# A change to a kernel

A Trainium2 kernel in raw Bass. Each change is traced through the code before it is run; then its result is given, and at the end why.

## The inputs

From the reference program:

~~~python
kernel_name = 'mk_decoder_postln_d1_seqx_r8_4ce92a'
~~~

The reference program's inputs, by name, type and shape:

~~~text
x: float32 [16, 64, 256]
ctx_512: float32 [16, 64, 64]
L0_attn_slope_rate: float32 [16, 1, 1]
L0_attn_w_qkv: float32 [256, 6144]
L0_attn_w_gate: float32 [256, 2048]
L0_attn_w_out: float32 [2048, 256]
L0_attn_rms_weight: float32 [2048]
L0_xattn_Wc: float32 [256, 256]
L0_xattn_bc: float32 [256]
L0_ffn_Wg: float32 [8, 256]
L0_ffn_w1: float32 [8, 704, 256]
L0_ffn_w3: float32 [8, 704, 256]
L0_ffn_w2: float32 [8, 256, 704]
~~~

## The kernel

This version passes the check below. Parts that the changes do not touch are left out, as marked.

~~~python
from contextlib import ExitStack
import concourse.bass as bass
import concourse.mybir as mybir
from concourse.alu_op_type import AluOpType as ALU
ACT = mybir.ActivationFunctionType
F32 = mybir.dt.float32
F32R = mybir.dt.float32r
I32 = mybir.dt.int32
U32 = mybir.dt.uint32
AX_X = mybir.AxisListType.X
P = 128
BATCHES, SEQ, HID = 16, 64, 256
T = BATCHES * SEQ
KT = HID // P
TT = T // P
H, D = 16, 128
HALF = 512
TH = HALF // P
PAIRS = H // 2
STEPS = 2 * H
GROUPS, HD = 4, 16
XH = GROUPS * 4
CTX = GROUPS * HD
VW = 2 * HD + 2
ROWS = 32
NR = P // ROWS
E, INTER = 8, 704
ITILES = -(-INTER // P)
HB = INTER // 2
ITAIL = INTER - (ITILES - 1) * P
# ... lines 31 to 36 left out
def decoder_layer(nc, d):
    with ExitStack() as ctx:
        def sb(name, shape, dt=F32):
            return ctx.enter_context(nc.sbuf_tensor(name, shape, dt))
        def psum(name):
            return ctx.enter_context(nc.psum_tensor(name, [P, 512], F32))
        def sem(name):
            return ctx.enter_context(nc.semaphore(name))
        acc = sb("acc", [P, TT, HID])
        rms_w = sb("rms_w", [P, H])
        slope = sb("slope", [P, H])
        ident = sb("ident", [P, P])
        ones = sb("ones", [P, P])
# ... lines 50 to 55 stand in the diff
        v_all = sb("v_all", [P, BATCHES, GROUPS, VW])
        wc = sb("wc", [P, KT, HID])
        wg = sb("wg", [P, KT, E])
        bc = sb("bc", [P, HID])
        st1 = sb("st1", [P, TT, 6])
        mv1 = sb("mv1", [P, TT, 2])
        rs1 = sb("rs1", [P, TT])
        z2 = [sb(f"z2_{i}", [P, HID]) for i in range(2)]
        st2 = sb("st2", [P, TT, 6])
        mv2 = sb("mv2", [P, TT, 2])
        rs2 = sb("rs2", [P, TT])
        x1T = [sb(f"x1T_{i}", [P, KT, P]) for i in range(2)]
        prob = [sb(f"prob{i}", [P, XH, SEQ]) for i in range(2)]
        pmax = sb("pmax", [P, XH])
        prec = sb("prec", [P, XH])
        probT = [sb(f"probT{i}", [P, 4, P]) for i in range(2)]
        xo = sb("xo", [P, HID])
        xoT = sb("xoT", [P, KT, P])
        x2T = sb("x2T", [P, KT, P])
        ms = sb("ms", [P, TT])
# ... lines 76 to 89 stand in the diff
        lower = sb("lower", [P, TT])
        upper = sb("upper", [P, TT])
        ratio = sb("ratio", [P, TT])
        w_best = [sb(f"w_best{i}", [P, TT]) for i in range(2)]
        w_part = sb("w_part", [P, 4, TT])
        weight = [sb(f"weight{i}", [P, TT]) for i in range(2)]
        counts = sb("counts", [P, E])
# ... lines 97 to 121 left out
        def early(name, shape, dt=F32):
            return region.enter_context(nc.sbuf_tensor(name, shape, dt))
# ... lines 124 to 163 left out
        sc_all = ctx.enter_context(nc.psum_tensor("ps_qkgv", [P, NR, 512], F32))
        ps_q, ps_k, ps_g, ps_v = (sc_all[:, r, :] for r in range(NR))
        ps_s, ps_o, ps_y0, ps_y1 = (psum(n) for n in ("ps_s", "ps_o", "ps_y0", "ps_y1"))
# ... lines 167 to 192 left out
        s_ya = [sem(f"y{i}_added") for i in range(2)]
        s_out = sem("out_stored")
        s_const, s_cm = sem("constants_made"), sem("constants_filled")
        s_zt, s_xz, s_rc = sem("zero_tile"), sem("x_sorted_zeroed"), sem("routing_constants")
        s_xr = sem("x_rows_loaded")
        s_kz, s_vz = sem("k_zeroed"), sem("v_zeroed")
# ... lines 199 to 207 stand in the diff
        s_pr = sem("sum_inverse")
# ... lines 209 to 217 stand in the diff
        s_seen = sem("stores_seen")
        s_row, s_tab = sem("row_table"), sem("tile_tables")
        s_w13, s_w2 = sem("w13_loaded"), sem("w2_loaded")
        s_xt = [sem(f"tile_loaded{i}") for i in range(2)]
# ... lines 222 to 228 left out
        s_ga = [[sem(f"gathered{k}_{t}") for t in range(TT)] for k in range(2)]
        s_c1, s_c2, s_c3, s_c4 = sem("added_first"), sem("added_second"), sem("bn3"), sem("mv3")
        s_e3, s_r3, s_x3 = sem("eps3"), sem("rstd3"), sem("x3_ready")
        ps_sc = [sc_all[:, r, :] for r in range(NR)]
# ... lines 233 to 239 stand in the diff
            last = eng.value_load(steps[0:1, 0:1], min_val=MIN_TILES - 6, max_val=MAX_TILES - 5) + 3
            even = eng.value_load(steps[0:1, 1:2], min_val=0, max_val=1)
            stage(-1, 1, False, True, False)
            stage(0, 0, True, True, False)
# ... lines 244 to 261 left out
        def _(sp):
# ... lines 263 to 282 left out
            for hh in range(2):
                sp.dma_start(ctx_rows[hh * SEQ:(hh + 1) * SEQ, :, :],
                             d["ctx"].rearrange("(b t) d -> t b d", t=SEQ)).then_inc(s_cl, 16)
            sp.wait_ge(s_zt, 1)
            sp.dma_start(sq_acc[:, :].rearrange("p (c n) -> p c n", n=HID),
                         zero[:, None, :].to_broadcast([P, T // HID, HID])).then_inc(s_zero, 16)
            sp.dma_start(acc[:, :, :], zero[:, None, :].to_broadcast([P, TT, HID])).then_inc(s_zero, 16)
            sp.dma_start(k_all[:, :, :, :].rearrange("p b f n -> p b (f n)"),
                         zero[:, None, :].to_broadcast([P, BATCHES, 2 * P])).then_inc(s_kz, 16)
            v_flat = v_all[:, :, :, :].rearrange("p b g n -> p (b g n)")
            sp.dma_start(v_flat.rearrange("p (c n) -> p c n", n=P),
                         zero[:, None, 0:P].to_broadcast([P, BATCHES * GROUPS * VW // P, P])).then_inc(s_vz, 16)
            with sp.Fori(1, PAIRS) as i:
                load_pair(i, False)
            sp.dma_start(x_rows[:, :, :], d["x"].rearrange("(t p) n -> p t n", p=P)).then_inc(s_xr, 16)
# ... lines 298 to 337 left out
        def _(act):
            act.dma_start(slope[:, :], d["slope"].to_broadcast([P, H])).then_inc(s_slope, 16)
            act.wait_ge(s_arg, 1)
            nc.scalar.activation(decay[:, :, :], decay[:, :, :], ACT.Exp, scale=-1.0).then_inc(s_exp, 1)
            act.wait_ge(s_wa[0], 16)
            nc.scalar.activation(wa_h[0][:, :, :, :], wa_raw[0][:, :, :, :], ACT.Copy).then_inc(s_ah, 1)
# ... lines 344 to 353 left out
            def high(s):
                a, c = s // 2, s % 2
                nc.scalar.activation(go_h[a][:, c * HALF:(c + 1) * HALF], go[s % 2][:, :], ACT.Copy).then_inc(s_gh, 1)
            def step(it, s, first):
# ... lines 358 to 369 left out
                if not (first and s == 0):
# ... lines 371 to 373 left out
                    nc.scalar.activation(o_sq[1 - par][:, :], ps_o[:, :], ACT.Square).then_inc(s_sq, 1)
                    high((s - 1) % 4)
                act.wait_ge(s_pg, n + 1)
                nc.scalar.activation(tg[par][:, :], ps_g[:, :], ACT.Tanh, scale=0.5).then_inc(s_g, 1)
# ... lines 378 to 381 left out
            for hh in range(2):
                rows = slice(hh * SEQ, (hh + 1) * SEQ)
                nc.scalar.activation(v_all[rows, :, :, hh * HD:(hh + 1) * HD],
                                     ctx_rows[rows, :, :].rearrange("p b (g d) -> p b g d", g=GROUPS),
                                     ACT.Copy).then_inc(s_va, 1)
            with act.Fori(1, PAIRS) as it:
# ... lines 388 to 391 left out
            nc.scalar.activation(o_sq[(STEPS - 1) % 2][:, :], ps_o[:, :], ACT.Square).then_inc(s_sq, 1)
            high(3)
            def exponentials(q, f):
                act.wait_ge(s_sub, 2 * q + f + 1)
                heads = prob[q % 2][:, f * XH // 2:(f + 1) * XH // 2, :]
# ... lines 397 to 403 stand in the diff
                        act.wait_ge(s_sc, p + 2)
                    nc.scalar.activation(x1T[(p + 3) % 2][:, :, :].rearrange("p k t -> p (k t)"),
                                         ps_o[:, 0:HID], ACT.Copy, scale=HD ** -0.5).then_inc(s_x1T, 1)
                if has(p - 1):
                    act.wait_ge(s_x2t, p)
                    if p >= 2:
# ... lines 410 to 432 stand in the diff
            def row_at(i):
                return act.value_load(one(row, i), min_val=0, max_val=E * T - P)
            first_rows = [row_at(i) for i in range(2)]
            act.wait_ge(s_scat, 2 * TT * 16)
# ... lines 437 to 473 left out
        def _(pool):
            nc.gpsimd.iota(dist[:, :], pattern=[[1, P]], base=0, channel_multiplier=-1,
                           allow_small_or_imprecise_dtypes=True).then_inc(s_dist, 1)
            nc.gpsimd.memset(visible[:, :], 1.0).then_inc(s_vis, 1)
            pool.wait_ge(s_vis, 1)
            nc.gpsimd.affine_select(out=visible[:, :], in_=visible[:, :], compare_op=ALU.is_ge, fill=0.0,
                                    base=0, pattern=[[1, P]], channel_multiplier=-1).then_inc(s_vis, 1)
            pool.wait_ge(s_vis, 2)
            nc.gpsimd.memset(visible[0:SEQ, SEQ:P], 0.0).then_inc(s_vis, 1)
            pool.wait_ge(s_dist, 1)
            pool.wait_ge(s_vis, 3)
            nc.gpsimd.tensor_tensor(dist[:, :], dist[:, :], visible[:, :], ALU.mult).then_inc(s_dist, 1)
            nc.gpsimd.memset(zero[:, :], 0.0).then_inc(s_zt, 1)
            nc.gpsimd.iota(numbers[:, :], pattern=[[1, TABLE]], base=0, channel_multiplier=0,
# ... lines 488 to 494 stand in the diff
            nc.gpsimd.memset(eps_ln[:, :], EPS_LN).then_inc(s_const, 1)
            pool.wait_ge(s_cm, 2)
            nc.gpsimd.affine_select(out=ident[:, :], in_=ident[:, :], compare_op=ALU.not_equal, fill=1.0,
                                    base=0, pattern=[[-1, P]], channel_multiplier=1).then_inc(s_const, 1)
            nc.gpsimd.affine_select(out=before[:, :], in_=ones[:, :], compare_op=ALU.is_gt, fill=0.0,
                                    base=0, pattern=[[1, P]], channel_multiplier=-1).then_inc(s_const, 1)
            pool.wait_ge(s_vz, 16)
            for hh in range(2):
                nc.gpsimd.memset(v_all[hh * SEQ:(hh + 1) * SEQ, :, :, 2 * HD + hh:2 * HD + hh + 1], 1.0
# ... lines 504 to 506 left out
            def add_squares(n, s):
                c = s % 2
                half = sq_acc[:, c * HALF:(c + 1) * HALF]
# ... lines 510 to 512 left out
                nc.gpsimd.tensor_tensor(half, half, o_sq[s % 2][:, :], ALU.add).then_inc(s_sqa, 1)
            for s in range(4):
                add_squares(s, s)
            with pool.Fori(1, PAIRS) as it:
                for s in range(4):
                    add_squares(4 * it + s, s)
            def inv_root(out, var, eps_ready, done, count, eps):
                if eps is not None:
                    nc.gpsimd.tensor_tensor(var, var, eps, ALU.add).then_inc(eps_ready, 1)
                    pool.wait_ge(eps_ready, count)
                nc.gpsimd.tensor_tensor(out, var, mhalf[:, 0:out.shape[1]], ALU.pow).then_inc(done, 1)
            pool.wait_ge(s_const, 4)
            pool.wait_ge(s_ms, 1)
            for ts in (slice(0, 1), slice(1, TT)):
# ... lines 527 to 542 stand in the diff
                for k in range(2):
# ... lines 544 to 565 stand in the diff
                                        ).then_inc(s_ga[k][t], 16)
            def stored(counts, nth):
                n = [pool.value_load(counts[0:1, par:par + 1], min_val=0, max_val=16 * MAX_TILES)
# ... lines 569 to 571 left out
                nc.gpsimd.tensor_tensor(seen[:, nth - 1:nth], ones[:, 0:1], ones[:, 0:1], ALU.add).then_inc(s_seen, 1)
                pool.wait_ge(s_seen, nth)
            pool.wait_ge(s_tab, 1)
            nc.gpsimd.tensor_tensor(seen[:, 0:1], ones[:, 0:1], ones[:, 0:1], ALU.add).then_inc(s_seen, 1)
            pool.wait_ge(s_ordered, 1)
# ... lines 577 to 582 left out
            for half in range(2):
                ts = slice(half * TT // 2, (half + 1) * TT // 2)
                pool.wait_ge(s_c4, (half + 1) * TT // 2)
                inv_root(rs3[:, ts], mv3[:, ts, 1], s_e3, s_r3, half + 1, eps_ln[:, :].to_broadcast([P, TT // 2]))
        @block.vector
        def _(dve):
# ... lines 589 to 591 left out
            nc.vector.tensor_tensor(decay[:, :, :], dist[:, None, :].to_broadcast([P, H, P]),
                                    slope[:, :, None].to_broadcast([P, H, P]), ALU.mult).then_inc(s_arg, 1)
            def split_x(c, base):
# ... lines 595 to 597 left out
                dve.wait_ge(s_hi, base)
                nc.vector.tensor_tensor(xl[:, :, toks], x_raw[:, :, toks], xh[:, :, toks],
                                        ALU.subtract).then_inc(s_xs[c], 1)
            def split_a(i, a, base):
                dve.wait_ge(s_wa[a], 16 * i + 16)
                nc.vector.tensor_copy(wa_h[a][:, :, :, :], wa_raw[a][:, :, :, :]).then_inc(s_hi, 1)
                dve.wait_ge(s_hi, base)
                nc.vector.tensor_tensor(wa_l[a][:, :, :, :], wa_raw[a][:, :, :, :], wa_h[a][:, :, :, :],
                                        ALU.subtract).then_inc(s_wasp[a], 1)
            def split_v(i, base):
# ... lines 608 to 610 left out
                dve.wait_ge(s_hi, base)
                nc.vector.tensor_tensor(wv_l[:, :, :], raw, wv_h[:, :, :], ALU.subtract).then_inc(s_wvsp, 1)
            split_x(0, 1)
            dve.wait_ge(s_ah, 1)
            nc.vector.tensor_tensor(wa_l[0][:, :, :, :], wa_raw[0][:, :, :, :], wa_h[0][:, :, :, :],
                                    ALU.subtract).then_inc(s_wasp[0], 1)
            dve.wait_ge(s_ah, 2)
            nc.vector.tensor_tensor(wv_l[:, :, :], wv_raw[:, :, :, :].rearrange("p k a e -> p k (a e)"),
                                    wv_h[:, :, :], ALU.subtract).then_inc(s_wvsp, 1)
            split_x(1, 2)
            dve.wait_ge(s_exp, 1)
            nc.vector.tensor_tensor(decay[:, :, :], decay[:, :, :],
                                    visible[:, None, :].to_broadcast([P, H, P]), ALU.mult).then_inc(s_decay, 1)
# ... lines 624 to 670 left out
            def scale_out(it):
                dve.wait_ge(s_wo, 16 * it + 16)
                for a in range(2):
                    r = rms_w[:, 2 * it + a:2 * it + a + 1] if isinstance(it, int) \
                        else rms_w[:, bass.ds(2 * it + a, 1)]
                    ins = nc.vector.tensor_scalar(wo_s[:, a, :], wo_raw[:, a, :], r, 0.5, ALU.mult, ALU.mult)
                ins.then_inc(s_wos, 1)
# ... lines 678 to 680 left out
                nc.vector.tensor_tensor(wo_l[:, :, :], wo_s[:, :, :], wo_h[:, :, :], ALU.subtract).then_inc(s_wosp, 1)
# ... lines 682 to 702 left out
            add_out(PAIRS - 1, 0)
            dve.wait_ge(s_pms, 1)
            nc.vector.tensor_scalar(ms[:, :], ps_q[:, 0:TT], 1.0 / (H * D), EPS_RMS, ALU.mult, ALU.add
                                    ).then_inc(s_ms, 1)
            add_out(PAIRS - 1, 1)
            dve.wait_ge(s_xr, 16)
            dve.wait_ge(s_va, 2)
            dve.wait_ge(s_kl, 16 * 16)
            dve.wait_ge(s_rms, 1)
            for b in range(2):
# ... lines 713 to 734 stand in the diff
                    if p >= 1:
                        dve.wait_ge(s_xo, p)
                    nc.vector.reciprocal(prec[:, :].rearrange("p (j h) -> p j h", h=2), got[:, :, 2 * HD:VW]
                                         ).then_inc(s_pr, 1)
                    dve.wait_ge(s_pr, p + 1)
                    if p >= 1:
                        dve.wait_ge(s_xot, p)
                    tt(xo[:, :].rearrange("p (j h d) -> p j h d", h=2, d=HD),
# ... lines 743 to 754 stand in the diff
                    for f in range(2):
                        tt(prob[q % 2][:, 8 * f:8 * f + 8, :].rearrange("p (r h) t -> p r h t", r=NR),
                           sc_all[:, :, f * P:(f + 1) * P].rearrange("p r (h t) -> p r h t", h=2),
                           pmax[:, :].rearrange("p (r f h) -> p r f h", r=NR, f=2)[:, :, f, :, None]
                           .to_broadcast([P, NR, 2, SEQ]), ALU.subtract).then_inc(s_sub, 1)
                if has(p + 4):
# ... lines 761 to 763 left out
                    nc.vector.scalar_tensor_tensor(out=acc[:, q, :], in0=acc[:, q, :], scalar=rms_r[:, q:q + 1],
                                                   in1=x_rows[:, q, :], op0=ALU.mult, op1=ALU.add).then_inc(s_z1, 1)
                    dve.wait_ge(s_z1, q + 1)
# ... lines 767 to 797 stand in the diff
                ins.then_inc(s_r, 1)
                dve.wait_ge(s_r, made[0])
# ... lines 800 to 806 stand in the diff
            table_step(tred(tiles_of[:, :], more[:, :, :], AX_X, ALU.add))
            src = tiles_of
            for i, hop in enumerate((1, 2, 4)):
                dst = run[i % 2]
                nc.vector.tensor_copy(dst[:, 0:hop], src[:, 0:hop])
                table_step(tt(dst[:, hop:], src[:, hop:], src[:, 0:E - hop], ALU.add))
                src = dst
            end = src
            table_step(tt(past[:, :, :], end[:, None, 0:E - 1].to_broadcast([P, NT, E - 1]),
                          numbers[:, :, None].to_broadcast([P, NT, E - 1]), ALU.is_le))
            table_step(ts1(skip[:, :], tiles_of[:, 0:E - 1], -float(P), float(T), ALU.mult, ALU.add))
# ... lines 818 to 827 left out
            ts1(steps[:, 1:2], parity_f[:, :], 1.0, None, ALU.add).then_inc(s_row, 1)
            table_step(tred(expert[:, :], past[:, :, :], AX_X, ALU.add))
            table_step(ts1(wrap[:, :], expert[:, :], float(SLOTS), -float(SLOTS), ALU.is_ge, ALU.mult))
            tt(place[:, :], expert[:, :], wrap[:, :], ALU.add)
            ts1(need[:, :], expert[:, :], 16.0, 16.0, ALU.mult, ALU.add)
            nc.vector.tensor_copy(which[:, :], expert[:, :])
            table_step(ts1(halves_of[:, 1, :], numbers[:, 0:MIN_TILES], 2.0, end[:, E - 2:E - 1],
                           ALU.mult, ALU.is_lt))
            table_step(tred(pairs_f[:, 1:2], halves_of[:, 1, :], AX_X, ALU.add))
            ts1(stores_lo[:, 0:1], pairs_f[:, 1:2], 16.0, None, ALU.mult)
            tt(w_part[:, 0, 0:1], end[:, E - 2:E - 1], pairs_f[:, 1:2], ALU.subtract)
            table_step(tt(w_part[:, 1, 0:1], end[:, E - 1:E], pairs_f[:, 0:1], ALU.subtract))
            ts1(stores_lo[:, 1:2], w_part[:, 0, 0:1], 16.0, None, ALU.mult)
# ... lines 841 to 855 stand in the diff
            weight_step(ts1(w_best[0][:, :], ratio[:, :], 1.0, None, ALU.add))
            weight_step(nc.vector.reciprocal(w_best[0][:, :], w_best[0][:, :]))
            weight_step(tt(w_best[1][:, :], w_best[0][:, :], ratio[:, :], ALU.mult))
            tt(w_part[:, 0, :], w_best[0][:, :], lower[:, :], ALU.mult)
            tt(w_part[:, 1, :], w_best[1][:, :], upper[:, :], ALU.mult)
            tt(w_part[:, 2, :], w_best[0][:, :], upper[:, :], ALU.mult)
            weight_step(tt(w_part[:, 3, :], w_best[1][:, :], lower[:, :], ALU.mult))
            tt(weight[0][:, :], w_part[:, 0, :], w_part[:, 1, :], ALU.add)
            weight_step(tt(weight[1][:, :], w_part[:, 2, :], w_part[:, 3, :], ALU.add))
            nc.vector.memset(counts[:, :], 0.0).then_inc(s_h[1], 1)
            def expert_stage(i, par, h, t, y):
                if h:
                    for c in range(2):
# ... lines 869 to 871 left out
                        tt(hid[:, c * HB:(c + 1) * HB], act_h[:, c * HB:(c + 1) * HB],
                           sc_all[:, 2 * c + 1, 0:HB], ALU.mult).then_inc(s_hm[c], 1)
                if y:
# ... lines 875 to 877 left out
                    nc.vector.tensor_copy(y_rows[1 - par][:, :], ps_x[:, 0:HID]).then_inc(s_yr, 1)
                if h:
# ... lines 880 to 883 left out
                    nc.vector.tensor_copy(hidT[par][0:ITAIL, 5, :], ps_o[0:ITAIL, P:2 * P]).then_inc(s_hT[1], 1)
            expert_steps(dve, expert_stage)
            for t in range(TT):
                dve.wait_ge(s_ga[0][t], 16)
                nc.vector.scalar_tensor_tensor(out=acc[:, t, :], in0=y_got[0][:, t, :], scalar=weight[0][:, t:t + 1],
                                               in1=x2[:, t, :], op0=ALU.mult, op1=ALU.add).then_inc(s_c1, 1)
            for t in range(TT):
                dve.wait_ge(s_ga[1][t], 16)
                dve.wait_ge(s_c1, t + 1)
                nc.vector.scalar_tensor_tensor(out=acc[:, t, :], in0=y_got[1][:, t, :], scalar=weight[1][:, t:t + 1],
                                               in1=acc[:, t, :], op0=ALU.mult, op1=ALU.add).then_inc(s_c2, 1)
                dve.wait_ge(s_c2, t + 1)
                nc.vector.bn_stats(st3[:, t, :], acc[:, t, :]).then_inc(s_c3, 1)
                dve.wait_ge(s_c3, t + 1)
                nc.vector.bn_aggr(mv3[:, t, :], st3[:, t, :]).then_inc(s_c4, 1)
            for half in range(2):
                dve.wait_ge(s_r3, half + 1)
                for u in range(half * TT // 2, (half + 1) * TT // 2):
                    ts1(acc[:, u, :], acc[:, u, :], mv3[:, u, 0:1], rs3[:, u:u + 1],
                        ALU.subtract, ALU.mult).then_inc(s_x3, 1)
        @block.tensor
        def _(pe):
            mm = nc.tensor.matmul
            def keep_busy(n, out, by, moving):
                for _ in range(n):
                    mm(out, by, moving, start=True, stop=True)
            def project(bank, a, which, c, done, first=False):
# ... lines 911 to 914 left out
                for i, (w, x, k) in enumerate(passes):
# ... lines 916 to 923 left out
                    ins = mm(bank[:, :], w[:, k, which, :], x[:, k, toks],
                             start=(i == 0), stop=(i == len(passes) - 1))
                ins.then_inc(done, 1)
            def values(n_v, c, part):
# ... lines 928 to 930 left out
                for j in range(2):
                    t0 = c * HALF + (2 * part + j) * P
                    for i, (x, w, k) in enumerate(passes):
                        ins = mm(ps_v[:, 2 * j * D:2 * (j + 1) * D], x[:, k, t0:t0 + P], w[:, k, :],
                                 start=(i == 0), stop=(i == len(passes) - 1))
                ins.then_inc(s_pv, 1)
            def scores(m, par):
# ... lines 938 to 941 left out
                for j in range(TH):
                    t = slice(j * P, (j + 1) * P)
                    ins = mm(ps_s[:, t], kT[par][:, t], qT[par][:, t], start=True, stop=True)
                ins.then_inc(s_s, 1)
            def attend(m, s, it_of):
# ... lines 947 to 951 left out
                for j in range(TH):
                    t = slice(j * P, (j + 1) * P)
                    ins = mm(ps_o[:, t], v_sb[c][:, j, a, :], pT[s % 2][:, t], start=True, stop=True)
                ins.then_inc(s_o, 1)
            def out_product(i, c):
                pe.wait_ge(s_gl, 4 * i + 3 + c)
                pe.wait_ge(s_wosp, i + 1)
                for b in range(2):
                    if not (isinstance(i, int) and i == 0 and c == 0):
                        pe.wait_ge(s_ya[b], 2 * i + c)
                    for t in range(2):
# ... lines 963 to 965 left out
                        for n, (g, w, a) in enumerate(passes):
                            ins = mm(ps_y[b][:, t * HID:(t + 1) * HID], g[:, t0:t0 + P], w[:, a, :],
                                     start=(n == 0), stop=(n == len(passes) - 1))
                    ins.then_inc(s_y[b], 1)
# ... lines 970 to 1009 left out
            keep_busy(6, ps_q[:, 0:HID], ones[:, :], wc[:, 0, :])
            pe.wait_ge(s_sqa, STEPS)
            for t in range(TT):
                ins = mm(ps_q[:, t:t + 1], sq_acc[:, t * P:(t + 1) * P], ones[:, 0:1], start=True, stop=True)
            ins.then_inc(s_pms, 1)
            out_product(PAIRS - 1, 1)
            pe.wait_ge(s_sq, STEPS)
            pe.wait_ge(s_ya[0], 2 * PAIRS)
            keep_busy(4, ps_s[:, 0:HID], ones[:, :], wc[:, 0, :])
            def turn(bank, src, done, n=KT):
                for k in range(n):
# ... lines 1021 to 1039 stand in the diff
                    if q == 0:
                        pe.wait_ge(s_ms, 1)
                    else:
                        pe.wait_ge(s_sub, 2 * q)
                    for f in range(2):
                        for b in range(2):
                            for r in range(NR):
                                rows = slice(r * ROWS, (r + 1) * ROWS)
                                cols = slice(b * SEQ, (b + 1) * SEQ)
# ... lines 1049 to 1116 stand in the diff
                return (pe.value_load(one(need, i), min_val=16, max_val=16 * E),
                        pe.value_load(one(place, i), min_val=0, max_val=SLOTS - 1))
            first_weights = weights_of(0)
            def expert_stage(i, par, h, t, y):
                nxt = 1 - par
                if h:
# ... lines 1123 to 1125 left out
                    for c in range(2):
                        if later(i, 1):
                            pe.wait_ge(s_hm[c], i)
                        for g in range(2):
                            for k in range(KT):
                                col = g * INTER + c * HB
                                ins = mm(sc_all[:, 2 * c + g, 0:HB], xtT[par][:, k, :],
                                         w13[:, bass.ds(at, 1), k, col:col + HB].rearrange("p a n -> p (a n)"),
                                         start=(k == 0), stop=(k == KT - 1))
                        ins.then_inc(s_h[c], 1)
# ... lines 1136 to 1140 left out
                if y:
# ... lines 1142 to 1148 left out
                    for k in range(ITILES):
                        rows = P if k < ITILES - 1 else ITAIL
                        ins = mm(ps_x[:, 0:HID], hidT[nxt][0:rows, k, :],
                                 w2[0:rows, bass.ds(at1, 1), k, :].rearrange("p a n -> p (a n)"),
                                 start=(k == 0), stop=(k == ITILES - 1))
                    ins.then_inc(s_yd, 1)
                if h:
# ... lines 1156 to 1160 left out
                    for k in range(ITILES):
                        rows = P if k < ITILES - 1 else ITAIL
                        bank, col = (ps_s, k) if k < 4 else (ps_o, k - 4)
                        ins = nc.tensor.transpose(bank[0:rows, col * P:(col + 1) * P], hid[:, k * P:k * P + rows],
                                                  ident[:, :])
                    ins.then_inc(s_ht, 1)
# ... lines 1167 to 1204 left out
~~~

## The check

Each version is built for the chip and then run in the instruction-level simulator with its race detector on. The run must end, and the outputs must be finite and agree with the reference within bounds. A version can fail by a data race, a semaphore race, a deadlock, NaN or inf, wrong values, a read of memory that it has not written, or a refusal by the build. The simulator fills memory that was never written with NaN and refuses most reads of bytes that still belong to an earlier tile. The race detector takes semaphore waits and drains, with what follows from them, as order. Queue order serves between TensorE's matmuls and transposes, except in the row-tile case below; on another engine it does not order a compute instruction's write after an earlier compute instruction's read, whatever the distance. It also counts as data races, when nothing orders them, two engines on one PSUM bank and 32-partition quadrant, reads included; two matmuls from different row tiles of one tiling mode into one bank and quadrant; and two Pool instructions in which different Q7 cores both read or both write the same 16 partitions, the cores being counted from each operand's start partition. A wait on an engine's compute instruction covers its earlier compute instructions. Most reads of SBUF or PSUM bytes last written under another tensor's name are refused, padding included.

## Change 1, to the kernel above

~~~diff
--- before.py
+++ after.py
@@ -50,6 +50,8 @@
         before = sb("before", [P, P])
         mhalf = sb("mhalf", [P, TT])
         eps_ln = sb("eps_ln", [P, 1])
+        off1 = sb("off1", [P, TT])
+        off2 = sb("off2", [P, TT])
         x_rows = sb("x_rows", [P, TT, HID])
         x2 = sb("x2", [P, TT, HID])
         k_all = sb("k_all", [P, BATCHES, 2, P])
@@ -76,14 +78,12 @@
         zero = sb("zero", [P, HID])
         numbers = sb("numbers", [P, TABLE])
         base = sb("base", [P, E])
-        logit = sb("logit", [P, TT, E])
         best = sb("best", [P, TT, E])
         best_at = sb("best_at", [P, TT, E], U32)
         chosen = sb("chosen", [P, TT, 2])
         pick = sb("pick", [P, TT, 2, E])
-        both = sb("both", [P, TT, E])
-        sofar = sb("sofar", [P, TT + 1, E])
-        pos = sb("pos", [P, TT, E])
+        sofar = sb("sofar", [P, TT + 1, 2, E])
+        slot_f = sb("slot_f", [P, TT, 2])
         pos_of = sb("pos_of", [P, TT, 2, E])
         slot_of = sb("slot_of", [P, TT, 2], U32)
         slot = [sb(f"slot{i}", [P, TT], U32) for i in range(2)]
@@ -199,9 +199,9 @@
         s_kl, s_cl, s_wl = sem("k_loaded"), sem("ctx_loaded"), sem("cross_weights_loaded")
         s_va = sem("v_arranged")
         s_pms, s_ms, s_rms = sem("squares_summed"), sem("mean_square"), sem("rms_ready")
-        s_z1, s_b1, s_m1, s_e1, s_r1 = sem("z1"), sem("bn1"), sem("mv1"), sem("eps1"), sem("rstd1")
+        s_z1, s_b1, s_m1, s_e1, s_r1 = sem("z1"), sem("bn1"), sem("mv1"), sem("eps_and_root1"), sem("off1_ready")
         s_x1, s_x1b = sem("x1_ready"), sem("x1_plus_bias")
-        s_z2, s_b2, s_m2, s_e2, s_r2 = sem("z2"), sem("bn2"), sem("mv2"), sem("eps2"), sem("rstd2")
+        s_z2, s_b2, s_m2, s_e2, s_r2 = sem("z2"), sem("bn2"), sem("mv2"), sem("eps_and_root2"), sem("off2_ready")
         s_x2 = sem("x2_ready")
         s_x1t, s_x1T = sem("x1_turned"), sem("x1T_ready")
         s_sc, s_mx, s_sub, s_pe = sem("cross_scores"), sem("row_max"), sem("max_off"), sem("exp_done")
@@ -209,9 +209,9 @@
         s_pt, s_pT = [sem(f"prob_turned{i}") for i in range(2)], [sem(f"probT_ready{i}") for i in range(2)]
         s_pvx, s_xo = sem("cross_values"), sem("xo_ready")
         s_xot, s_xoT, s_wcd = sem("xo_turned"), sem("xoT_ready"), sem("wc_done")
-        s_x2t, s_x2T, s_rt, s_lg = sem("x2_turned"), sem("x2T_ready"), sem("router_done"), sem("logits_ready")
+        s_x2t, s_x2T, s_rt = sem("x2_turned"), sem("x2T_ready"), sem("router_done")
         s_sort, s_at, s_ch, s_pk2 = sem("logits_sorted"), sem("places_found"), sem("choice_numbers"), sem("choice_made")
-        s_both, s_cnt, s_pos, s_po2 = sem("choices_added"), sem("rows_counted"), sem("position_ready"), sem("slots_found")
+        s_both, s_cnt, s_pos = sem("choices_added"), sem("rows_counted"), sem("slot_found")
         s_slots, s_scat, s_ordered = sem("slots_ready"), sem("rows_scattered"), sem("slots_ordered")
         s_tot, s_r, s_w = sem("totals_counted"), sem("table_step"), sem("weight_step")
         s_dif, s_rexp = sem("logit_difference"), sem("ratio_ready")
@@ -233,7 +233,7 @@
         ps_pt = [ps_s, ps_o]
         ps_x1, ps_x = ps_y0, ps_y1
         block = ctx.enter_context(nc.Block())
-        CROSS_STEPS = range(-4, TT + 2)
+        CROSS_STEPS = range(-4, TT + 3)
         def has(p):
             return 0 <= p < TT
         def expert_steps(eng, stage):
@@ -397,7 +397,36 @@
                 ins = nc.scalar.activation(heads, heads, ACT.Exp)
                 if f == 1:
                     ins.then_inc(s_pe, 1)
+            def prob_copy(q, b):
+                act.wait_ge(s_pt[b], q + 1)
+                if q >= 1:
+                    act.wait_ge(s_pvx, q)
+                nc.scalar.activation(probT[b][:, :, :].rearrange("p j t -> p (j t)"),
+                                     ps_pt[b][:, :], ACT.Copy).then_inc(s_pT[b], 1)
             for p in CROSS_STEPS:
+                if has(p + 1):
+                    prob_copy(p + 1, 0)
+                if has(p):
+                    act.wait_ge(s_xot, p + 1)
+                    if p >= 1:
+                        act.wait_ge(s_wcd, p)
+                    nc.scalar.activation(xoT[:, :, :].rearrange("p k t -> p (k t)"),
+                                         ps_x[:, 0:HID], ACT.Copy).then_inc(s_xoT, 1)
+                if has(p + 1):
+                    prob_copy(p + 1, 1)
+                if has(p + 3):
+                    q = p + 3
+                    act.wait_ge(s_r1, q + 1)
+                    nc.scalar.activation(x_rows[:, q, :], acc[:, q, :], ACT.Identity, bias=off1[:, q:q + 1],
+                                         scale=rs1[:, q:q + 1]).then_inc(s_x1, 1)
+                if has(p - 1):
+                    q = p - 1
+                    act.wait_ge(s_r2, q + 1)
+                    nc.scalar.activation(x2[:, q, :], z2[q % 2][:, :], ACT.Identity, bias=off2[:, q:q + 1],
+                                         scale=rs2[:, q:q + 1]).then_inc(s_x2, 1)
+                if has(p + 2):
+                    for f in range(2):
+                        exponentials(p + 2, f)
                 if has(p + 3):
                     act.wait_ge(s_x1t, p + 4)
                     if p + 2 >= 1:
@@ -410,23 +439,6 @@
                         act.wait_ge(s_rt, p - 1)
                     nc.scalar.activation(x2T[:, :, :].rearrange("p k t -> p (k t)"),
                                          ps_s[:, 0:HID], ACT.Copy).then_inc(s_x2T, 1)
-                if has(p):
-                    act.wait_ge(s_xot, p + 1)
-                    if p >= 1:
-                        act.wait_ge(s_wcd, p)
-                    nc.scalar.activation(xoT[:, :, :].rearrange("p k t -> p (k t)"),
-                                         ps_x[:, 0:HID], ACT.Copy).then_inc(s_xoT, 1)
-                if has(p + 2):
-                    exponentials(p + 2, 0)
-                if has(p + 1):
-                    for b in range(2):
-                        act.wait_ge(s_pt[b], p + 2)
-                        if p >= 0:
-                            act.wait_ge(s_pvx, p + 1)
-                        nc.scalar.activation(probT[b][:, :, :].rearrange("p j t -> p (j t)"),
-                                             ps_pt[b][:, :], ACT.Copy).then_inc(s_pT[b], 1)
-                if has(p + 2):
-                    exponentials(p + 2, 1)
             act.wait_ge(s_row, 1)
             def load_tile(r, par):
                 act.dma_start(xt_rows[par][:, :], x_sorted[bass.ds(r, P), :]).then_inc(s_xt[par], 16)
@@ -488,7 +500,9 @@
                            allow_small_or_imprecise_dtypes=True).then_inc(s_rc, 1)
             nc.gpsimd.iota(base[:, :], pattern=[[T, E]], base=0, channel_multiplier=0,
                            allow_small_or_imprecise_dtypes=True).then_inc(s_rc, 1)
-            nc.gpsimd.memset(sofar[:, 0, :], 0.0).then_inc(s_rc, 1)
+            nc.gpsimd.memset(sofar[:, 0, 1, :], 0.0).then_inc(s_rc, 1)
+            nc.gpsimd.iota(sofar[:, 0, 0, :], pattern=[[T // P, E]], base=0, channel_multiplier=0,
+                           allow_small_or_imprecise_dtypes=True).then_inc(s_rc, 1)
             nc.gpsimd.memset(ident[:, :], 0.0).then_inc(s_cm, 1)
             nc.gpsimd.memset(ones[:, :], 1.0).then_inc(s_cm, 1)
             nc.gpsimd.memset(mhalf[:, :], -0.5).then_inc(s_const, 1)
@@ -527,16 +541,8 @@
                 inv_root(rms_r[:, ts], ms[:, ts], None, s_rms, 1, None)
             pool.wait_ge(s_wl, 48)
             def scatter(q):
-                pool.wait_ge(s_pos, q + 1)
-                nc.gpsimd.tensor_tensor(pos_of[:, q, :, :], pick[:, q, :, :],
-                                        pos[:, q, None, :].to_broadcast([P, 2, E]), ALU.mult
-                                        ).then_inc(s_po2, 1)
-                for n, half in enumerate((4, 2, 1)):
-                    pool.wait_ge(s_po2, 4 * q + n + 1)
-                    nc.gpsimd.tensor_tensor(pos_of[:, q, :, 0:half], pos_of[:, q, :, 0:half],
-                                            pos_of[:, q, :, half:2 * half], ALU.add).then_inc(s_po2, 1)
-                pool.wait_ge(s_po2, 4 * q + 4)
-                nc.gpsimd.tensor_copy(slot_of[:, q, :], pos_of[:, q, :, 0]).then_inc(s_slots, 1)
+                pool.wait_ge(s_pos, 2 * q + 2)
+                nc.gpsimd.tensor_copy(slot_of[:, q, :], slot_f[:, q, :]).then_inc(s_slots, 1)
                 pool.wait_ge(s_slots, q + 1)
                 if q == 0:
                     pool.wait_ge(s_xz, 32)
@@ -544,22 +550,26 @@
                     pool.indirect_dma_start(
                         out=x_sorted, out_offset=bass.IndirectOffsetOnAxis(ap=slot_of[:, q, k:k + 1], axis=0),
                         in_=x2[:, q, :], in_offset=None).then_inc(s_scat, 16)
+            def root_and_offset(q, mv, rs, off, eps_and_root, done):
+                inv_root(rs[:, q:q + 1], mv[:, q, 1:2], eps_and_root, eps_and_root, 2 * q + 1, eps_ln[:, :])
+                pool.wait_ge(eps_and_root, 2 * q + 2)
+                nc.gpsimd.tensor_scalar(off[:, q:q + 1], mv[:, q, 0:1], rs[:, q:q + 1], -1.0, ALU.mult, ALU.mult
+                                        ).then_inc(done, 1)
             for p in CROSS_STEPS:
                 if has(p + 3):
                     q = p + 3
                     pool.wait_ge(s_x1, q + 1)
                     nc.gpsimd.tensor_tensor(acc[:, q, :], x_rows[:, q, :], bc[:, :], ALU.add).then_inc(s_x1b, 1)
-                if p == TT - 1:
-                    scatter(p - 2)
+                if has(p - 3) and p < TT:
+                    scatter(p - 3)
                 if has(p + 4):
-                    q = p + 4
-                    pool.wait_ge(s_m1, q + 1)
-                    inv_root(rs1[:, q:q + 1], mv1[:, q, 1:2], s_e1, s_r1, q + 1, eps_ln[:, :])
+                    pool.wait_ge(s_m1, p + 5)
+                    root_and_offset(p + 4, mv1, rs1, off1, s_e1, s_r1)
                 if has(p):
                     pool.wait_ge(s_m2, p + 1)
-                    inv_root(rs2[:, p:p + 1], mv2[:, p, 1:2], s_e2, s_r2, p + 1, eps_ln[:, :])
-                if has(p - 2) and p != TT - 1:
-                    scatter(p - 2)
+                    root_and_offset(p, mv2, rs2, off2, s_e2, s_r2)
+                if has(p - 3) and p >= TT:
+                    scatter(p - 3)
             def gather(k, t):
                 pool.indirect_dma_start(out=y_got[k][:, t, :], out_offset=None, in_=y_sorted,
                                         in_offset=bass.IndirectOffsetOnAxis(ap=slot[k][:, t:t + 1], axis=0)
@@ -713,22 +723,6 @@
                 dve.wait_ge(s_ya[b], 2 * PAIRS)
             tt, tred = nc.vector.tensor_tensor, nc.vector.tensor_reduce
             for p in CROSS_STEPS:
-                if has(p + 3):
-                    q = p + 3
-                    dve.wait_ge(s_r1, q + 1)
-                    nc.vector.tensor_scalar(x_rows[:, q, :], acc[:, q, :], mv1[:, q, 0:1], rs1[:, q:q + 1],
-                                            ALU.subtract, ALU.mult).then_inc(s_x1, 1)
-                if has(p + 2):
-                    q = p + 2
-                    dve.wait_ge(s_sc, q + 1)
-                    tred(pmax[:, :].rearrange("p (r c) -> p r c", r=NR),
-                         sc_all[:, :, 0:2 * P].rearrange("p r (c t) -> p r c t", t=SEQ), AX_X, ALU.max
-                         ).then_inc(s_mx, 1)
-                if has(p - 1):
-                    q = p - 1
-                    dve.wait_ge(s_r2, q + 1)
-                    nc.vector.tensor_scalar(x2[:, q, :], z2[q % 2][:, :], mv2[:, q, 0:1], rs2[:, q:q + 1],
-                                            ALU.subtract, ALU.mult).then_inc(s_x2, 1)
                 if has(p):
                     dve.wait_ge(s_pvx, p + 1)
                     got = ps_x[:, 0:XH // 2 * VW].rearrange("p (j c) -> p j c", c=VW)
@@ -743,12 +737,21 @@
                        got[:, :, 0:2 * HD].rearrange("p j (h d) -> p j h d", h=2),
                        prec[:, :].rearrange("p (j h) -> p j h", h=2)[:, :, :, None]
                        .to_broadcast([P, XH // 2, 2, HD]), ALU.mult).then_inc(s_xo, 1)
-                if has(p - 2):
-                    q = p - 2
+                if has(p - 3):
+                    q = p - 3
                     dve.wait_ge(s_cnt, q + 1)
-                    tt(pos[:, q, :], ps_x1[:, E:2 * E], base[:, :], ALU.add).then_inc(s_pos, 1)
+                    for k in range(2):
+                        nc.vector.tensor_tensor_reduce(out=pos_of[:, q, k, :], in0=ps_x1[:, E:2 * E],
+                                                       in1=pick[:, q, k, :], scale=1.0, scalar=0.0, op0=ALU.mult,
+                                                       op1=ALU.add, accum_out=slot_f[:, q, k:k + 1]).then_inc(s_pos, 1)
                 if has(p + 2):
                     q = p + 2
+                    dve.wait_ge(s_sc, q + 1)
+                    if q >= 1:
+                        dve.wait_ge(s_sub, 2 * q)
+                    tred(pmax[:, :].rearrange("p (r c) -> p r c", r=NR),
+                         sc_all[:, :, 0:2 * P].rearrange("p r (c t) -> p r c t", t=SEQ), AX_X, ALU.max
+                         ).then_inc(s_mx, 1)
                     dve.wait_ge(s_mx, q + 1)
                     if q >= 2:
                         dve.wait_ge(s_pt[1], q - 1)
@@ -767,31 +770,27 @@
                     nc.vector.bn_stats(st1[:, q, :], acc[:, q, :]).then_inc(s_b1, 1)
                     dve.wait_ge(s_b1, q + 1)
                     nc.vector.bn_aggr(mv1[:, q, :], st1[:, q, :]).then_inc(s_m1, 1)
+                if has(p - 2):
+                    q = p - 2
+                    dve.wait_ge(s_rt, q + 1)
+                    nc.vector.max(best[:, q, :], ps_x1[:, 0:E]).then_inc(s_sort, 1)
+                    dve.wait_ge(s_sort, q + 1)
+                    nc.vector.max_index(best_at[:, q, :], best[:, q, :], ps_x1[:, 0:E]).then_inc(s_at, 1)
+                    dve.wait_ge(s_at, q + 1)
+                    tt(pick[:, q, :, :], numbers[:, None, 0:E].to_broadcast([P, 2, E]),
+                       best_at[:, q, 0:2, None].to_broadcast([P, 2, E]), ALU.is_equal).then_inc(s_pk2, 1)
+                    dve.wait_ge(s_pk2, q + 1)
+                    tt(sofar[:, q + 1, :, :], sofar[:, q, :, :], pick[:, q, :, :], ALU.add).then_inc(s_both, 1)
                 if has(p):
                     dve.wait_ge(s_wcd, p + 1)
                     dve.wait_ge(s_x1b, p + 1)
+                    if p >= 2:
+                        dve.wait_ge(s_x2, p - 1)
                     tt(z2[p % 2][:, :], ps_x[:, 0:HID], acc[:, p, :], ALU.add).then_inc(s_z2, 1)
                     dve.wait_ge(s_z2, p + 1)
                     nc.vector.bn_stats(st2[:, p, :], z2[p % 2][:, :]).then_inc(s_b2, 1)
                     dve.wait_ge(s_b2, p + 1)
                     nc.vector.bn_aggr(mv2[:, p, :], st2[:, p, :]).then_inc(s_m2, 1)
-                if has(p - 1):
-                    q = p - 1
-                    dve.wait_ge(s_rt, q + 1)
-                    nc.vector.tensor_copy(logit[:, q, :], ps_x1[:, 0:E]).then_inc(s_lg, 1)
-                    dve.wait_ge(s_lg, q + 1)
-                    nc.vector.max(best[:, q, :], logit[:, q, :]).then_inc(s_sort, 1)
-                    dve.wait_ge(s_sort, q + 1)
-                    nc.vector.max_index(best_at[:, q, :], best[:, q, :], logit[:, q, :]).then_inc(s_at, 1)
-                    dve.wait_ge(s_at, q + 1)
-                    nc.vector.tensor_copy(chosen[:, q, :], best_at[:, q, 0:2]).then_inc(s_ch, 1)
-                    dve.wait_ge(s_ch, q + 1)
-                    tt(pick[:, q, :, :], numbers[:, None, 0:E].to_broadcast([P, 2, E]),
-                       chosen[:, q, :, None].to_broadcast([P, 2, E]), ALU.is_equal).then_inc(s_pk2, 1)
-                    dve.wait_ge(s_pk2, q + 1)
-                    tt(both[:, q, :], pick[:, q, 0, :], pick[:, q, 1, :], ALU.add).then_inc(s_both, 1)
-                    dve.wait_ge(s_both, 2 * q + 1)
-                    tt(sofar[:, q + 1, :], sofar[:, q, :], both[:, q, :], ALU.add).then_inc(s_both, 1)
             made = [0]
             def table_step(ins):
                 made[0] += 1
@@ -800,7 +799,7 @@
             ts1 = nc.vector.tensor_scalar
             NT = TABLE
             dve.wait_ge(s_tot, 1)
-            table_step(nc.vector.tensor_copy(counts[:, :], ps_s[:, 0:E]))
+            table_step(tt(counts[:, :], ps_s[:, 0:E], base[:, :], ALU.subtract))
             table_step(ts1(counts[:, :], counts[:, :], 1.0 / P, None, ALU.mult))
             table_step(tt(more[:, :, :], counts[:, :, None].to_broadcast([P, E, TT]),
                           numbers[:, None, 0:TT].to_broadcast([P, E, TT]), ALU.is_gt))
@@ -841,15 +840,17 @@
             ts1(stores_all[:, 0:1], pairs_f[:, 0:1], 16.0, None, ALU.mult)
             ts1(stores_all[:, 1:2], w_part[:, 1, 0:1], 16.0, None, ALU.mult)
             ts1(free_at[:, :], end[:, :], 1.0, None, ALU.add).then_inc(s_tab, 1)
-            dve.wait_ge(s_po2, 4 * TT)
-            tt(slot[0][:, :], pos_of[:, :, 0, 0], pos_of[:, :, 1, 0], ALU.min)
-            tt(slot[1][:, :], pos_of[:, :, 0, 0], pos_of[:, :, 1, 0], ALU.max).then_inc(s_ordered, 1)
+            dve.wait_ge(s_pos, 2 * TT)
+            tt(slot[0][:, :], slot_f[:, :, 0], slot_f[:, :, 1], ALU.min)
+            tt(slot[1][:, :], slot_f[:, :, 0], slot_f[:, :, 1], ALU.max).then_inc(s_ordered, 1)
             steps_w = [0]
             def weight_step(ins):
                 steps_w[0] += 1
                 ins.then_inc(s_w, 1)
                 dve.wait_ge(s_w, steps_w[0])
             tt(ratio[:, :], best[:, :, 1], best[:, :, 0], ALU.subtract).then_inc(s_dif, 1)
+            nc.vector.tensor_copy(chosen[:, :, :], best_at[:, :, 0:2]).then_inc(s_ch, 1)
+            dve.wait_ge(s_ch, 1)
             tt(lower[:, :], chosen[:, :, 0], chosen[:, :, 1], ALU.is_lt)
             tt(upper[:, :], chosen[:, :, 0], chosen[:, :, 1], ALU.is_gt)
             dve.wait_ge(s_rexp, 1)
@@ -1021,19 +1022,20 @@
                     ins = nc.tensor.transpose(bank[:, k * P:(k + 1) * P], src(k), ident[:, :])
                 ins.then_inc(done, 1)
             for p in CROSS_STEPS:
+                if p < 0:
+                    keep_busy(3, ps_x[:, 0:HID], ones[:, :], wc[:, 0, :])
                 if has(p):
-                    pe.wait_ge(s_pe, p + 1)
                     if p >= 1:
-                        if p >= 2:
-                            pe.wait_ge(s_x2T, p - 1)
-                        pe.wait_ge(s_x1T, min(p + 3, TT))
-                    elif p == 0:
-                        pe.wait_ge(s_x1T, 3)
+                        pe.wait_ge(s_z2, p)
                     for b in range(2):
-                        if p >= 1:
-                            pe.wait_ge(s_pT[b], p)
-                        turn(ps_pt[b], lambda j: prob[p % 2][:, 8 * b + 2 * j:8 * b + 2 * j + 2, :]
-                             .rearrange("p h t -> p (h t)"), s_pt[b], 4)
+                        pe.wait_ge(s_pT[b], p + 1)
+                    for j in range(XH // 2):
+                        f, r = j // NR, j % NR
+                        for b in range(2):
+                            ins = mm(ps_x[b * SEQ:(b + 1) * SEQ, j * VW:(j + 1) * VW],
+                                     probT[f][:, r, b * SEQ:(b + 1) * SEQ],
+                                     v_all[:, 2 * p + b, 2 * f + r // 2, :], start=True, stop=True)
+                    ins.then_inc(s_pvx, 1)
                 if has(p + 2):
                     q = p + 2
                     pe.wait_ge(s_x1T, q + 1)
@@ -1049,68 +1051,68 @@
                                 ins = mm(ps_sc[r][cols, f * P:(f + 1) * P], x1T[q % 2][rows, f, cols],
                                          k_all[rows, 2 * q + b, f, :], start=True, stop=True)
                     ins.then_inc(s_sc, 1)
+                if has(p - 3):
+                    q = p - 3
+                    pe.wait_ge(s_both, q + 1)
+                    pe.wait_ge(s_at, min(q + 1, TT))
+                    if q == TT - 1:
+                        pe.wait_ge(s_x2T, TT)
+                        for k in range(2):
+                            ins = mm(ps_s[:, 0:E], ones[:, :], sofar[:, TT, k, :], start=(k == 0), stop=(k == 1))
+                        ins.then_inc(s_tot, 1)
+                    for n, (of, rows) in enumerate(((ones, sofar), (before, pick))):
+                        for k in range(2):
+                            ins = mm(ps_x1[:, E:2 * E], of[:, :], rows[:, q, k, :], start=(n == 0 and k == 0),
+                                     stop=(n == 1 and k == 1))
+                    ins.then_inc(s_cnt, 1)
+                if has(p + 1):
+                    q = p + 1
+                    pe.wait_ge(s_pe, q + 1)
+                    pe.wait_ge(s_x1T, min(q + 2, TT))
+                    if p >= 2:
+                        pe.wait_ge(s_x2T, p - 1)
+                    for b in range(2):
+                        turn(ps_pt[b], lambda j: prob[q % 2][:, 8 * b + 2 * j:8 * b + 2 * j + 2, :]
+                             .rearrange("p h t -> p (h t)"), s_pt[b], 4)
                 if has(p):
-                    if p >= 1:
-                        pe.wait_ge(s_z2, p)
-                    keep_busy(1, ps_x[:, 0:HID], ones[:, :], wc[:, 0, :])
-                if has(p + 3):
-                    q = p + 3
-                    pe.wait_ge(s_x1, q + 1)
-                    if has(p):
-                        pe.wait_ge(s_pT[1], p + 1)
-                    elif q >= 1:
-                        pe.wait_ge(s_x1T, q)
-                    turn(ps_o, lambda k: x_rows[:, q, k * P:(k + 1) * P], s_x1t)
-                if has(p):
-                    for b in range(2):
-                        pe.wait_ge(s_pT[b], p + 1)
-                    for j in range(XH // 2):
-                        f, r = j // NR, j % NR
-                        for b in range(2):
-                            ins = mm(ps_x[b * SEQ:(b + 1) * SEQ, j * VW:(j + 1) * VW],
-                                     probT[f][:, r, b * SEQ:(b + 1) * SEQ],
-                                     v_all[:, 2 * p + b, 2 * f + r // 2, :], start=True, stop=True)
-                    ins.then_inc(s_pvx, 1)
-                if has(p - 1):
-                    q = p - 1
-                    pe.wait_ge(s_x2, q + 1)
-                    if has(p):
-                        pe.wait_ge(s_pT[0], p + 1)
-                    else:
-                        pe.wait_ge(s_x2T, q)
-                    turn(ps_s, lambda k: x2[:, q, k * P:(k + 1) * P], s_x2t)
+                    pe.wait_ge(s_xo, p + 1)
+                    turn(ps_x, lambda k: xo[:, k * P:(k + 1) * P], s_xot)
                 if has(p - 2):
                     q = p - 2
-                    pe.wait_ge(s_both, 2 * q + 2)
-                    pe.wait_ge(s_lg, q + 1)
-                    if q == TT - 1:
-                        pe.wait_ge(s_x2T, TT)
-                        mm(ps_s[:, 0:E], ones[:, :], sofar[:, TT, :], start=True, stop=True).then_inc(s_tot, 1)
-                    mm(ps_x1[:, E:2 * E], ones[:, :], sofar[:, q, :], start=True, stop=False)
-                    mm(ps_x1[:, E:2 * E], before[:, :], both[:, q, :], start=False, stop=True).then_inc(s_cnt, 1)
-                if has(p):
-                    pe.wait_ge(s_x1T, min(p + 4, TT))
-                    keep_busy(1, ps_o[:, 0:HID], ones[:, :], wc[:, 0, :])
-                if has(p - 1):
-                    q = p - 1
                     pe.wait_ge(s_x2T, q + 1)
                     if q >= 1:
-                        pe.wait_ge(s_pos, q)
+                        pe.wait_ge(s_at, q)
+                    if q >= 2:
+                        pe.wait_ge(s_pos, 2 * q - 2)
                     for k in range(KT):
                         ins = mm(ps_x1[:, 0:E], x2T[:, k, :], wg[:, k, :], start=(k == 0), stop=(k == KT - 1))
                     ins.then_inc(s_rt, 1)
-                if has(p):
-                    pe.wait_ge(s_xo, p + 1)
-                    turn(ps_x, lambda k: xo[:, k * P:(k + 1) * P], s_xot)
-                if has(p):
-                    keep_busy(1, ps_s[:, 0:HID], ones[:, :], wc[:, 0, :])
-                elif has(p + 2):
-                    keep_busy(3, ps_s[:, 0:HID], ones[:, :], wc[:, 0, :])
                 if has(p):
                     pe.wait_ge(s_xoT, p + 1)
                     for k in range(KT):
                         ins = mm(ps_x[:, 0:HID], xoT[:, k, :], wc[:, k, :], start=(k == 0), stop=(k == KT - 1))
                     ins.then_inc(s_wcd, 1)
+                if has(p + 3):
+                    q = p + 3
+                    pe.wait_ge(s_x1, q + 1)
+                    if has(p + 1):
+                        pe.wait_ge(s_pT[1], p + 2)
+                    elif q >= 1:
+                        pe.wait_ge(s_x1T, q)
+                    turn(ps_o, lambda k: x_rows[:, q, k * P:(k + 1) * P], s_x1t)
+                if has(p - 1):
+                    q = p - 1
+                    if not has(p):
+                        pe.wait_ge(s_z2, TT)
+                        keep_busy(8, ps_x[:, 0:HID], ones[:, :], wc[:, 0, :])
+                    pe.wait_ge(s_x2, q + 1)
+                    if has(p + 1):
+                        pe.wait_ge(s_pT[0], p + 2)
+                    else:
+                        pe.wait_ge(s_pT[0], TT)
+                        if q >= 1:
+                            pe.wait_ge(s_x2T, q)
+                    turn(ps_s, lambda k: x2[:, q, k * P:(k + 1) * P], s_x2t)
             keep_busy(14, ps_o[:, 0:HID], ones[:, :], wc[:, 0, :])
             pe.wait_ge(s_tab, 1)
             def weights_of(i):
~~~

### Trace

1. The hunks in order.
 - New SBUF `off1`, `off2`. `logit`, `both`, `pos` go. `sofar` becomes [P, 9, 2, E], and `slot_f` appears.
 - `s_lg` and `s_po2` go. `s_pos` now counts two per tile.
 - `CROSS_STEPS` becomes -4..10, with TT = 8.
 - ACT: new order; it takes over x1 into `x_rows` and x2 into `x2`; `prob_copy` reads `ps_s`/`ps_o`.
 - Pool: `sofar[:, 0, 0, :]` gets an iota; scatter shrinks to a cast at p-3; `root_and_offset` makes `rs` and `off`.
 - DVE: normalisations leave; slots come from `tensor_tensor_reduce` on `ps_x1[:, E:2*E]` at p-3; routing reads `ps_x1[:, 0:E]` directly at p-2; z2 gains a wait on `s_x2`.
 - Tables: `counts` subtracts `base`, slots are ordered from `slot_f`, and `chosen` is made late.
 - PE: new order in banks `ps_x` (= `ps_y1`), `ps_x1` (= `ps_y0`), `ps_s`, `ps_o`; `keep_busy(3, ps_x...)` for p < 0; `keep_busy(8, ps_x...)` in the tail.

2. Values of the new seed. `sofar[:, 0, 0, :]` is 8e on every partition. The ones matmul sums 128 partitions: 1024e = T*e, which equals `base`. Half 1 starts at 0. Position = seed + earlier picks + `before` times picks of both k, as before. `counts` takes the sum at TT minus `base`, giving 128 times the partition sums' old value in the same convention. Closed.

3. Offsets. x1 = acc*rs + (-mean*rs). Pool computes mean*rs*(-1) with both factors per partition. In `inv_root` the eps add raises `s_e1` to 2q+1, the pow raises it to 2q+2, then the offset waits 2q+2. Counts hold for q = 0 (1, 2) and q = 7 (15, 16). Closed.

4. Legality. `tensor_tensor_reduce` takes one PSUM input (`ps_x1`) and one SBUF input (`pick`), so the rule of at most one PSUM tensor input holds. `max` and `max_index` read PSUM as fp32. Pool touches only SBUF in `root_and_offset` and in the cast. All new operands are SBUF for Pool. Nothing refused on these grounds.

5. Does the schedule cycle? PE at p: values(p) waits `s_pT` p+1, made by ACT at p-1. scores(p+2) waits x1T(p+2), ACT at p-1. turn(p+1) waits exp(p+1), ACT at p-1, which waits sub(p+1), DVE at p-1. xo(p) is the first DVE work at p and needs only values(p). ACT `prob_copy(p+1, 0)` needs turn(p+1), issued before the xo turn. z2(p) waits `s_x2` p-1, which is x2(p-2), ACT at p-1. x2(p-1) needs root2(p-1), Pool at p-1. In the tail at p = 8, x2(7) needs `s_r2` 8 from p = 7. No cycle.

6. `ps_s` and `ps_o`. turn(p+1) overwrites x1T(p+2)'s source, guarded by `s_x1T` min(q+2, TT), and x2T(p-2)'s source, guarded by `s_x2T` p-1. The x1 turn into `ps_o` waits `s_pT[1]` p+2, the x2 turn into `ps_s` waits `s_pT[0]` p+2. At p = 3: `s_x1T` 6, `s_x2T` 2, `s_pT` 5. Each covers its reader. Closed.

7. `ps_x` within the loop. values(p) waits `s_z2` p. The xo turn waits `s_xo` p+1, so DVE has finished reading `got`. The wc matmul waits `s_xoT` p+1. Closed from p = 0 on.

8. `ps_x` before p = 0. At p = -4 the PE runs `keep_busy(3, ps_x[:, 0:HID], ...)`. `ps_x` is `ps_y1`, the bank that `out_product(PAIRS - 1, 1)` filled and that DVE's last `add_out(PAIRS - 1, 1)` drains. Which wait orders that drain before the new write? Between them PE executes `pe.wait_ge(s_sq, STEPS)`, `pe.wait_ge(s_ya[0], 2 * PAIRS)` and `keep_busy(4, ps_s...)`. `s_ya[0]` names the drain of `ps_y0`. `s_ya[1]` has no final wait on PE; DVE alone waits on both. The removed code's `keep_busy` in the steps before 0 used `ps_s`, and its first `ps_x` write came at p = 0, behind scores and exponentials that depend on later DVE work. The body of `add_out` is left out. If it drains bank 0 first, as the loop order in `out_product` suggests, `s_ya[0]` = 16 says nothing about bank 1. So a race is likely here, though a hidden line decides.

9. `ps_x1`, count half against logits half. Both lie in the same bank, all quadrants. PE at step p issues, in order: counts(p-3) into `ps_x1[:, E:2*E]` with `s_cnt`; turn(p+1); xo turn; then the router for q = p-2 into `ps_x1[:, 0:E]`. DVE at step p does xo(p), then `dve.wait_ge(s_cnt, q + 1)` and two `tensor_tensor_reduce` reads of `ps_x1[:, E:2*E]` for p-3. Must the router wait for those reads?

10. Take p = 3. PE: counts(0) raises `s_cnt` to 1. DVE then reads for tile 0, raising `s_pos` to 1 and 2. The router has q = 1: `s_x2T` 2, `s_at` 1, and no `s_pos` wait, since `if q >= 2` fails. `s_at` 1 is max_index(0), DVE at p = 2. `s_x2T` 2 is x2T(1), ACT at p = 2. Neither follows the slot reads of tile 0.

11. A middle trip, p = 5. counts(2), slot reads of tile 2 raise `s_pos` to 5 and 6. The router has q = 3 and waits `s_pos` 2*3-2 = 4, which is tile 1. Tile 2's reads would need 6. At p = 9 the router has q = 7 and waits 12, while tile 6's reads raise it to 13 and 14. The wait is one tile short on every trip.

12. Does another wait between counts and router close it? turn(p+1) waits `s_pe` p+2, from sub(p+1) at DVE step p-1. `s_x1T` and `s_x2T` come from ACT step p-1. The xo turn waits `s_xo` p+1, but xo(p) precedes the slot reads on DVE, and a wait covers only earlier instructions. The slot reads themselves need `s_cnt` of this same step, so nothing from step p-1 can follow them. No line orders the read with the router matmul.

13. The columns are disjoint, but the Trainium skill's PSUM page makes collisions a matter of bank and quadrant, not address, and a TensorE write beside a VectorE read is one. Order between counts(p-3) and the slot reads of tile p-4 does hold: `s_both` p-2 comes from DVE at p-1, after them. The gap is only the router.

14. Rest. `x2` is read by scatter behind `s_slots`, which follows the routing of the same tile. `s_pos` 16 before ordering the slots matches 2*TT. `chosen` is made with an `s_ch` wait before use. `pmax` waits `s_sub` 2q. The extra iota precedes later Pool work that DVE waits on through `s_x1b`, before `sofar` is first read. No earlier NaN or wrong value appears.

15. Weighing. The certain fault is the unordered pair in `ps_x1`: router matmul of tile p-2 against DVE's slot reads of tile p-3, first at p = 3. The probable one, met even earlier, is `keep_busy` on `ps_y1` at p = -4 without `s_ya[1]`. Both are PSUM bank races, so the forecast is a data race.

Verdict before the run: it fails with a data race (chance of passing: 5 in 100).

### Result

The version failed with a data race.

~~~text
PsumBankConflict: PSUM bank conflict (core 0): DVE READ(ps_y1) and the earlier PE WRITE(ps_y1) both use PSUM bank 7, partitions 0-31, and nothing orders them: the earlier instruction is PE instruction #1641 and engine DVE is only synchronized with PE instructions through #1632.
Prior Instruction I-2864 :  PE Matmult out=[dt.float32@ps_y1_set:[[512, 128], [1, 256]]] in=[dt.float32@wc_set:[[512, 128], [1, 256]], dt.float32@ones_set:[[128, 128], [1, 128]]] start_tensor_calc=True stop_tensor_calc=True tile_size=(128, 128) tile_position=(0, 0) 
Current Instruction I-1653 : DVE TensorTensor wait:S[y1_done]>=16 out=[dt.float32@acc_set+1536:[[2048, 128], [1, 512]]] in=[dt.float32@acc_set+1536:[[2048, 128], [1, 512]], dt.float32@ps_y1_set:[[512, 128], [1, 512]]] op=AluOpType.add  update:S[y1_added]++1
~~~

## Trying a fix

Step 8 found it: PE #1641, I-2864, is `keep_busy(3, ps_x...)` writing `ps_y1`, bank 7, unordered with DVE's I-1653, whose completion raises `y1_added`. PE needs `s_ya[1]` at `2 * PAIRS`. Steps 9 to 12 found the sibling: the router needs `s_pos` at `2 * q`.

~~~diff
--- before.py
+++ after.py
@@ -1017,4 +1017,5 @@
             pe.wait_ge(s_sq, STEPS)
             pe.wait_ge(s_ya[0], 2 * PAIRS)
+            pe.wait_ge(s_ya[1], 2 * PAIRS)
             keep_busy(4, ps_s[:, 0:HID], ones[:, :], wc[:, 0, :])
             def turn(bank, src, done, n=KT):
@@ -1083,6 +1084,5 @@
                     if q >= 1:
                         pe.wait_ge(s_at, q)
-                    if q >= 2:
-                        pe.wait_ge(s_pos, 2 * q - 2)
+                        pe.wait_ge(s_pos, 2 * q)
                     for k in range(KT):
                         ins = mm(ps_x1[:, 0:E], x2T[:, k, :], wg[:, k, :], start=(k == 0), stop=(k == KT - 1))
~~~

The first wait puts the last drain of `ps_y1` before any `keep_busy` on it. The second, under `if q >= 1`, puts tile q-1's two slot reads before the router matmul. Those reads need only `values(p)` and `s_cnt`, both earlier on PE, so no cycle forms; slot increments of tile q follow a later count matmul. What remains is a fault hidden behind the first, such as an operand form that the simulator refuses. Chance of passing: 86 in 100.

The patched version passed the check.

The run confirms the two waits together and no hidden fault; neither was tested alone, nor was the patched version run on a chip. The patch cures the fault. Standing before `keep_busy(4, ps_s...)`, the first wait gives up that filler's overlap with the last drain. "need only `values(p)` and `s_cnt`" holds for PE work of that step; DVE also waits `s_xot` at p, from the step before.

## Why change 1 failed

The deciding rule is in the check and in the Trainium skill's PSUM page: two engines on one bank and quadrant must be ordered, whatever the columns; it decides the `ps_x1` pair too. Before the change, the first `ps_x` write stood behind `pe.wait_ge(s_pe, p + 1)`, which follows DVE's waits on both `s_ya[b]`. A chip would be harmed if the accesses overlap. Also, `start=True` overwrites columns 0 to 255, so an early write destroys undrained sums.

The trace in hindsight. The reported pair was found in step 8. It rested on the left-out body of `add_out`, guessing that bank 0 is drained first; the message confirms that `s_ya[0]` did not cover the bank 1 drain. Steps 9 to 13 name a second race in `ps_x1`, which the code supports. No run reported it, and the patched version orders that pair with `pe.wait_ge(s_pos, 2 * q)` from q = 1.

Step 2 is false in "giving 128 times the partition sums' old value". Subtracting `base` gives exactly the old sum, a factor of 1; the 1/P scaling follows, as before. Step 5 is too narrow in "needs only `values(p)`": from p = 1 on, `xo(p)` also waits for `s_xot` at p, which the PE raises at step p-1, so its finding of no cycle stands.

To carry over. When filler matmuls move to another PSUM bank, check that the new write is ordered after the last drain of that very bank, by a direct wait or by a chain of waits, since a wait on a sibling bank's semaphore need not cover it. When a reader moves to a new step of a pipelined loop, recount the semaphore value that its last read reaches against what the next writer of that bank waits for, and see whether another chain of waits orders the two.
